# A change to a kernel

A Trainium2 kernel in raw Bass. Each change is traced through the code before it is run; then its result is given, and at the end why.

## The inputs

From the reference program:

~~~python
kernel_name = 'mk_recurrent_d1_jaxref_r4_062429'
_drawn_inputs = setup_inputs
def setup_inputs(seed: int=0):
    np.random.seed(seed)
    _w = jnp.asarray
    def _L0_attn_setup():
        import jax, jax.numpy as jnp
        import numpy as np
        DIM = 256
        NUM_HEADS = 16
        DIM_HEAD = DIM // NUM_HEADS
        NORM = DIM_HEAD ** (-0.5)
        key = jax.random.key(seed)
        k0, k1, k2, k3 = jax.random.split(key, 4)
        B, N = (2, 512)
        x = jax.random.normal(k0, (B, N, DIM), dtype=jnp.float32)
        Wq = jax.random.normal(k1, (NUM_HEADS, DIM_HEAD, DIM_HEAD), dtype=jnp.float32) * DIM_HEAD ** (-0.5)
        Wp = jax.random.normal(k2, (DIM, DIM), dtype=jnp.float32) * DIM ** (-0.5)
        bp = jax.random.normal(k3, (DIM,), dtype=jnp.float32) * 0.01
        return {'x': x, 'Wq': Wq, 'Wp': Wp, 'bp': bp}
    _L0_attn_in = _L0_attn_setup()
    def _L0_ffn_setup():
        import jax, jax.numpy as jnp
        import numpy as np
        import math
        BETA = 0.9
        THRESHOLD = 1.0
        NUM_STEPS = 5
        ALPHA = 2.0
        @jax.custom_vjp
        def spike_fn(u):
            return (u > 0).astype(u.dtype)
        def _spike_fwd(u):
            return (spike_fn(u), u)
        def _spike_bwd(u, g):
            s = jnp.pi / 2.0 * ALPHA * u
            return (g * (ALPHA / 2.0) / (1.0 + s * s),)
        spike_fn.defvjp(_spike_fwd, _spike_bwd)
        key = jax.random.key(seed)
        k1, k2, k3 = jax.random.split(key, 3)
        n_embd = 256
        x = jax.random.normal(k1, (4, 512, n_embd), dtype=jnp.float32)
        W_fc = jax.random.normal(k2, (4 * n_embd, n_embd), dtype=jnp.float32) / math.sqrt(n_embd)
        W_proj = jax.random.normal(k3, (n_embd, 4 * n_embd), dtype=jnp.float32) / math.sqrt(4 * n_embd)
        return {'x': x, 'W_fc': W_fc, 'W_proj': W_proj}
    _L0_ffn_in = _L0_ffn_setup()
    _d = {'L0_attn_x': _L0_attn_in['x'], 'L0_attn_Wq': _L0_attn_in['Wq'], 'L0_attn_Wp': _L0_attn_in['Wp'], 'L0_attn_bp': _L0_attn_in['bp'], 'L0_ffn_W_fc': _L0_ffn_in['W_fc'], 'L0_ffn_W_proj': _L0_ffn_in['W_proj']}
    _x0 = _d['L0_attn_x']
    _d['L0_attn_x'] = jax.random.normal(jax.random.fold_in(jax.random.key(seed), 1), (16, 1024, 256), dtype=_x0.dtype)
    del _x0
    return _d
def setup_inputs(seed=0):
    import zlib
    import numpy as np
    out = dict(_drawn_inputs(seed))
    spreads = {}
    factors = {'L0_attn_bp': 8.0}
    for name, (base, spread) in spreads.items():
        noise = np.random.default_rng([zlib.crc32(name.encode()), seed]).standard_normal(out[name].shape)
        drawn = base * np.exp(spread * noise) if base else spread * noise
        out[name] = jnp.asarray(drawn.astype(out[name].dtype))
    for name, factor in factors.items():
        out[name] = (out[name] * factor).astype(out[name].dtype)
    return out
~~~

## The kernel

This version passes the check below. Parts that the changes do not touch are left out, as marked.

~~~python
from contextlib import ExitStack
from concourse import mybir
FP32 = mybir.dt.float32
FP16 = mybir.dt.float16
BF16 = mybir.dt.bfloat16
INT32 = mybir.dt.int32
ALU = mybir.AluOpType
ACT = mybir.ActivationFunctionType
AX = mybir.AxisListType
B, N, D = 16, 1024, 256
H, DH = 16, 16
F = 4 * D
P = 128
TT = N // P
KD = D // P
KF = F // P
HALF = 512
NH = N // HALF
G = 4
NG = H // G
UNITS = NH * NG
STEPS = UNITS * TT
STRIP = P // G
ROUND = 2
LAG = 7
BLOCKS = {0: 3, 3: 4, 7: 3, 10: 3, 13: 3}
SHARE = [3, 4, 3, 3, 3]
TURNS = [(2 * TT * unit + at, length) for unit in range(UNITS) for at, length in BLOCKS.items()]
LAP = 2
BASES = (0, 64)
ROWS = 64 + 49
LN_EPS = 1e-5
BETA, THRESHOLD, SPIKE_STEPS = 0.9, 1.0, 5
QS = 1024.0
SCORE_SCALE = 4.0 / (QS * QS)
TWO_CROW = 0x6C006C00
CROW = 4096.0
SHIFT = 15.5
R2MAX = 130.0
XS = 1024.0
WS = 4096.0
HS = 64.0
RS = 1024.0
WMAX = 15.0
# ... lines 45 to 47 left out
    def count(y):
        mem, spikes = np.float32(0), 0
        for _ in range(SPIKE_STEPS):
            reset = np.float32(mem - np.float32(THRESHOLD) > 0)
            mem = np.float32(np.float32(np.float32(BETA) * mem) + y) - reset * np.float32(THRESHOLD)
            spikes += int(mem - np.float32(THRESHOLD) > 0)
        return spikes
# ... lines 55 to 62 left out
FC, Y, PROJ, XT, Q, C = "fc", "y", "proj", "xt", "q", "c"
COUNT = {FC: KF * NH, Y: TT // 2, PROJ: TT // 2, XT: KD * NH, Q: KD * NH, C: NH}
PREP = [(XT, k) for k in range(4)] + [(Q, k) for k in range(4)] + [(C, k) for k in range(2)]
TAIL = [(PROJ, k) for k in range(2, 4)]
BANK = {FC: [k % KF % 3 for k in range(16)], Y: [1, 2, 1, 2], PROJ: [2, 0, 2, 0], XT: [0, 0, 2, 0], Q: [1, 2, 0, 0], C: [1, 2]}
TERMS = ((0, 0), (0, 1), (1, 0))
PIECES = {FC: 6, Y: 48, PROJ: 12}
COLUMNS = {FC: 2, Y: 1, PROJ: 1}
PLAIN = [(XT, 2, 0, 0), (XT, 3, 1, 0), (Q, 0, 2, 0), (Q, 1, 3, 0), (Q, 2, 4, 0), (Q, 3, 4, -1), (C, 0, 5, 0), (C, 1, 6, 0)]
def prep_groups(exact):
    return [group for group in PREP if not (exact and group[0] == C)]
def prep_bank(n):
    return n % 3
def stretches(first, last):
    return (0, 0, 12, 29, 40) if first else (0, 9, 18, 27, 36) if last else (0, 9, 20, 30, 40)
def streams(first, last):
    early = [[(0, FC, k) for k in range(1, 8)] + [(-1, PROJ, 2), (-1, PROJ, 3)],
             [(0, FC, k) for k in range(8)] + [(-1, PROJ, 2)]]
    second = [[(0, Y, 0), (0, FC, 8), (0, Y, 1)], [(-1, PROJ, 3), (0, Y, 1), (0, Y, 0)]]
    if first:
        early = [[], []]
        second = [[(0, Y, 0), (0, Y, 1), (0, FC, 8)], [(0, Y, 1), (0, Y, 0), None]]
    return [(early, [12] * 9), (second, [48, 48, 12] if first else [60, 48]),
            ([[(0, FC, k) for k in range(9, 16)] + [(0, PROJ, 0), (0, PROJ, 1)], [(0, FC, k) for k in range(8, 16)] + [(0, PROJ, 0)]], [12] * 9),
            ([[(0, Y, 2), None if last else (1, FC, 0), (0, Y, 3)], [(0, PROJ, 1), (0, Y, 3), (0, Y, 2)]], [60, 48])]
def slot_starts(begin, end, lengths):
    share = [SHARE[i % len(BLOCKS)] for i in range(begin, end)]
    at, slot, starts = 0, begin, []
    for n, length in enumerate(lengths):
        upto = max(slot + 1, begin + round((at + length) / sum(lengths) * (end - begin)))
        own = share[slot - begin:upto - begin]
        starts += [(at + length * sum(own[:i]) / sum(own), slot + i) for i in range(upto - slot)]
        at, slot = at + length, upto
    return starts
def plan(first, last, exact):
    slots, ends = [[] for _ in TURNS], {}
    begins = stretches(first, last)
    for n, (pair, lengths) in enumerate(streams(first, last)):
        if not pair[0]:
            continue
        starts = slot_starts(begins[n], begins[n + 1], lengths)
        pieces = []
        for rows, groups in enumerate(pair):
            at = 0
            for group in groups:
                if group is None:
                    at += 12
                    continue
                kind = group[1]
                for i in range(PIECES[kind]):
                    pieces.append((at, rows, group, i))
                    at += COLUMNS[kind]
        opened = {pair[1][0]} if n != 1 or not first else set()
        for at, rows, group, i in sorted(pieces):
            kind = group[1]
            slot = [index for start, index in starts if start <= at + 1e-6][-1]
            own = [other for other in pieces if other[2] == group]
            later = group in opened or any(other[0] < at - COLUMNS[kind] * i for other in own if other[1] != rows)
            if exact:
                if i == PIECES[kind] - 1 and later:
                    slots[slot].append(group + (None, 0, True, True))
            else:
                slots[slot].append(group + (rows, i, not later, later))
            if i == PIECES[kind] - 1 and later:
                ends[group] = slot + 0.99
        if last:
            continue
        whole = []
        if n == 1:
            whole = [(XT, k, (8 if first else 11) + k) for k in range(2)]
        if n == 2:
            at = [[index for start, index in starts if 12 * half - 1e-6 <= start < 12 * half + 12 - 1e-6] for half in range(9)]
            whole = [(kind, k, at[half][which]) for kind, k, half, which in PLAIN]
        for kind, k, slot in whole:
            if not (exact and kind == C):
                slots[slot].append((1, kind, k, None, 0, True, True))
                ends[(1, kind, k)] = slot + 0.98
    if exact:
        for pieces in slots:
            pieces.sort(key=lambda piece: piece[2] if piece[1] == Y else 0)
    ahead = [(0, FC, k) for k in range(KF)] if first else []
    for group in ahead:
        ends[group] = -1.0 + 0.1 * group[2]
    return ahead, slots, ends
def placed(first, last, at):
    usual, own = stretches(False, False), stretches(first, last)
    n = max(n for n in range(4) if usual[n] <= at)
    return own[n] + (at - usual[n]) * (own[n + 1] - own[n]) / (usual[n + 1] - usual[n])
# ... lines 151 to 155 left out
        self.q_out = sem(f"{way}_q_out")
# ... lines 157 to 160 left out
        self.xhi_set = sem(f"{way}_xhi_set")
# ... lines 162 to 170 left out
        self.qhi_set = sem(f"{way}_qhi_set")
# ... lines 172 to 188 left out
        self.sq_set = sem(f"{way}_sq_set")
# ... lines 190 to 197 left out
        self.pe_done = {kind: sem(f"{way}_pe_{kind}") for kind in COUNT}
def build(nc, x, wq_t, wq_e, wp_s, bp, wfc_t, wfc_rows, wproj_t, consts, q_scratch, c_scratch, q_own_scratch,
# ... lines 200 to 204 left out
    with ctx:
        def sb(name, shape, dtype):
            return ctx.enter_context(nc.sbuf_tensor(name, shape, dtype))
        def sem(name):
            return ctx.enter_context(nc.semaphore(name))
# ... lines 210 to 226 left out
        q_hi = sb("q_hi", [P, KD, N], FP16)
# ... lines 228 to 235 left out
        NE = 4 * ROUND
# ... lines 237 to 245 left out
        def halves(tensor):
            flat = tensor[:, :, :].rearrange("p a b -> p (a b)").bitcast(FP16)
            return flat.rearrange("p (s a b) -> p s a b", s=2, a=tensor.shape[1])
        w_fc16, w_proj16, w_p16, h_t16, scaled_t16 = (halves(t) for t in (w_fc, w_proj, w_p, h_t, acc_t))
        xn_t16 = [halves(t) for t in xn_t]
# ... lines 251 to 264 left out
        scores = [ctx.enter_context(nc.psum_tensor(f"scores{i}", [P, 2, HALF], FP32)) for i in range(2)]
        acc = ctx.enter_context(nc.psum_tensor("acc", [P, HALF], FP32))
        aux = [ctx.enter_context(nc.psum_tensor(f"aux{i}", [P, HALF], FP32)) for i in range(3)]
# ... lines 268 to 283 left out
        bounded, general = Signals(sem, "bounded"), Signals(sem, "general")
        def wait(eng, semaphore, value):
            if not (isinstance(value, int) and value <= 0):
                eng.wait_ge(semaphore, value)
        def wait_apart(eng, semaphore, value):
            wait(eng, semaphore, value)
            eng.nop(nofuse=True)
        def emptied(s, kind, b, k):
            return {FC: (s.fc_taken, b * 16 + (k + 1)), Y: (s.y_set, b * 4 + (k + 1)), PROJ: (s.s_set, b * 4 + (k + 1)),
                    XT: (s.xnt_set, b * 4 + (k + 1)), Q: (s.qlo_set, b * 4 + (k + 1)), C: (s.c_set, b * 2 + (k + 1))}[kind]
        block = ctx.enter_context(nc.Block())
        def batches(eng, body):
            body(0, 0, True, False)
            with nc.Fori(1, B - LAP, LAP, engines=(eng.engine,), hint_back_edge=True) as b:
                for n in range(LAP):
                    body(b + n, (1 + n) % 2, False, False)
            body(B - 1, (B - 1) % 2, False, True)
        def in_general(eng, run):
            eng.wait_ge(bounded.out_done, B * 32)
            eng.wait_ge(flag_set, 1)
            beyond = eng.value_load(flag[0:1, 0:1], min_val=0, max_val=1)
            with eng.If(beyond > 0):
                run(general, True)
        @block.sync
        def _(sp):
# ... lines 309 to 321 left out
            def run(s, exact):
                stack_loads = 16 * (4 if exact else 14)
                def load_x(b):
                    wait_apart(sp, s.pe_done[XT], b * 4)
                    wait_apart(sp, s.vones_set, b * 4)
                    sp.dma_start(x_tok[:, :, :], x_v[b, :, :, :]).then_inc(s.x_in, 16)
                def store_q(b):
# ... lines 329 to 331 left out
                    if exact:
                        for k in range(KD):
                            sp.dma_start(q_own_scratch[8 * k:8 * k + 8, :, :], q_own[:, k, :]).then_inc(s.q_out, 16)
                        wait_apart(sp, s.q_out, b * 32 + 32)
                        return
                    for part, q in enumerate((q_hi, q_lo)):
                        for k in range(KD):
                            sp.dma_start(q_scratch[8 * k:8 * k + 8, part, :, :], q[:, k, :]).then_inc(s.q_out, 16)
                    sp.wait_ge(s.c_set, b * 2 + 2)
                    sp.dma_start(c_scratch, c_row[:, :]).then_inc(s.c_out, 16)
                    wait_apart(sp, s.q_out, b * 64 + 64)
                    wait_apart(sp, s.c_out, b * 16 + 16)
                def load_stack(b, g):
# ... lines 345 to 360 left out
                def store_out(b, half):
                    sp.wait_ge(s.comb_set, b * 4 + (2 * half + 2))
                    sp.dma_start(out_v[b, :, 4 * half:4 * half + 4, :], x_out[:, :, :]).then_inc(s.out_done, 16)
                def load_again(b, half):
                    wait(sp, s.out_done, b * 32 + 16 * half)
                    sp.dma_start(x_out[:, :, :], x_v[b, :, 4 * half:4 * half + 4, :]).then_inc(s.x_again, 16)
                def place_max(b):
                    sp.wait_ge(s.max_set, b * 129 + 129)
                    sp.dma_start(max_scratch, row_max_t).then_inc(s.max_out, 16)
                    wait_apart(sp, s.max_out, b * 16 + 16)
                    wait(sp, s.scored, b * 128)
                    for half in range(NH):
                        for odd, base in enumerate(BASES):
                            sp.dma_start(q_rows[half][base + 32:base + 33, :, :],
                                         max_scratch.rearrange("(a i w s t) n -> w s a i (t n)", a=1, w=2, i=H // 2, s=NH)[odd, half]) \
                                .then_inc(s.max_in, 16)
                def load_checks():
                    sp.wait_ge(s.pe_done[XT], B * 4)
                    sp.wait_ge(s.vones_set, B * 4)
                    sp.dma_start(fc_rows[:, :, :], wfc_rows.rearrange("(k p) d -> p k d", p=P)).then_inc(checks_in, 16)
                    sp.dma_start(proj_again[:, :, :], wproj_t).then_inc(checks_in, 16)
                def collect_bound():
                    sp.wait_ge(used_set, 12)
                    sp.dma_start(bound_scratch, used_most[:, :]).then_inc(flag_out, 16)
                    sp.wait_ge(flag_out, 16)
                    sp.dma_start(used_all, bound_scratch.rearrange("p a -> a p")).then_inc(flag_in, 16)
# ... lines 387 to 393 left out
                for g in range(NG):
                    load_stack(0, g)
                def body(b, parity, first, last):
                    if exact:
                        place_max(b)
# ... lines 399 to 423 left out
        def _(pe):
            def run(s, exact):
                def product(out, a, b, first=True, last=True):
                    for n, (x, y) in enumerate(TERMS):
                        ins = nc.tensor.matmul(out, a(x), b(y), start=first and n == 0, stop=last and n == 2)
                    return ins
                def half_piece(b, parity, kind, k, rows, i, begins, ends, bank):
                    here = slice(64 * rows, 64 * rows + 64)
                    x, y = TERMS[i % 3]
# ... lines 433 to 451 left out
                def half_ready(b, kind, k):
                    return s.half_done[kind], b * COUNT[kind] + (k + 1 - (KF if kind == FC else 0))
                def whole_group(b, parity, kind, k, bank):
                    half = k // KF if kind == FC else k // 2
                    cols = slice(half * HALF, (half + 1) * HALF)
# ... lines 457 to 497 left out
                    else:
                        pe.wait_ge(s.sq_set, b * 4 + (2 * k + 2))
                        for chunk in range(KD):
                            ins = nc.tensor.matmul(bank[0:H, :], head_sum[:, chunk, :], q_sq[:, chunk, k * HALF:(k + 1) * HALF],
                                                   start=chunk == 0, stop=chunk == KD - 1)
                    ins.then_inc(s.pe_done[kind], 1)
                def sums(b, at, upto):
                    while at < upto:
# ... lines 506 to 509 left out
                        if j == 0 and low == 0:
                            wait(pe, s.acct_set, b * 8 + unit)
                            if half == 0:
                                pe.wait_ge(s.vones_set, b * 4 + (g + 1))
# ... lines 514 to 538 left out
                def score(bank, head, half, j):
                    base, at = BASES[head % 2], head // 2
                    if not exact:
                        return nc.tensor.matmul(bank, key_stack[base:base + 49, at, j * P:(j + 1) * P],
                                                query_stack[base:base + 49, at, half * HALF:(half + 1) * HALF], start=True, stop=True)
                    nc.tensor.matmul(bank, q_rows[j // 4][base:base + DH, at, j % 4 * P:(j % 4 + 1) * P],
                                     q_rows[half][base:base + DH, at, :], start=True, stop=False)
                    return nc.tensor.matmul(bank, pick_max[base:base + 33, :], q_rows[half][base:base + 33, at, :], start=False, stop=True)
                def score_tile(b, tile):
                    unit, j = tile // (2 * TT), tile // 2 % TT
                    half, g = unit // NG, unit % NG
                    if tile % (2 * TT) == 0 and half == 0 and not exact:
                        pe.wait_ge(s.stack_in[g], b * 224 + 224)
                    wait(pe, s.exp_done, b * 128 + (tile - 1))
                    for n in range(2):
                        ins = score(scores[tile % 2][:, n, :], G * g + 2 * (tile % 2) + n, half, j)
                    ins.then_inc(s.scored, 1)
# ... lines 556 to 575 left out
                if exact:
                    pe.wait_ge(fold_again, 1)
                def body(b, parity, first, last):
                    ahead, slots, _ = plan(first, last, exact)
                    if exact:
                        wait(pe, s.exp_done, b * 128)
                        row_maxima(b)
                    if first:
# ... lines 584 to 588 left out
                    def bank_free(group):
                        offset, kind, k = group
                        bank = BANK[kind][k]
                        before, of, which = holder[bank]
                        pe.wait_ge(*emptied(s, of, b + before, which))
                        holder[bank] = group
                        return aux[bank]
                    def side(piece):
# ... lines 597 to 607 left out
                        if ends and i == 0:
                            pe.wait_ge(*half_ready(b + offset, kind, k))
                        ins = half_piece(b + offset, (parity + offset) % 2, kind, k, rows, i, begins, ends, bank)
                        if ends and i == PIECES[kind] - 1:
                            ins.then_inc(s.pe_done[kind], 1)
                        if begins and i == PIECES[kind] - 1:
                            ins.then_inc(s.half_done[kind], 1)
# ... lines 615 to 627 left out
                        score_tile(b, at + 1)
                        early = len(pieces) if length == 3 else len(pieces) * 3 // 5
                        for piece in pieces[:early]:
                            side(piece)
                        score_tile(b, at + 2)
                        for piece in pieces[early:]:
                            side(piece)
                        if length == 4:
                            score_tile(b, at + 3)
                batches(pe, body)
                sums(B - 1, 2 * STEPS - LAG, 2 * STEPS)
                for (kind, k), free in zip(TAIL, ((s.y_set, B * 4), (s.s_set, (B - 1) * 4 + 2))):
                    pe.wait_ge(*free)
                    whole_group(B - 1, (B - 1) % 2, kind, k, aux[BANK[kind][k]])
            run(bounded, False)
            in_general(pe, run)
        @block.scalar
        def _(act):
            def run(s, exact):
                def x_hi(k, bank):
                    chunk, half = k % 2, k // 2
                    act.wait_ge(s.pe_done[XT], k + 1)
                    nc.scalar.activation(xn_t16[0][:, 0, chunk, half * HALF:(half + 1) * HALF], bank[:, :], ACT.Copy,
                                         scale=XS).then_inc(s.xhi_set, 1)
                def tanh(b, k):
                    act.wait_ge(s.cnt_link, b * 20 + (k + 1) * 5)
                    nc.scalar.activation(y_sb[:, k % 2, :], cnt[:, k, :], ACT.Tanh, scale=0.5 / SPIKE_STEPS).then_inc(s.th_set, 1)
                if not exact:
                    act.wait_ge(wq_in, H * 16)
                    nc.scalar.activation(w_q16[:, 0, :, :], w_q[:, :, :], ACT.Copy, scale=WS).then_inc(wq_split, 1)
                if not exact:
                    for k in range(4):
                        x_hi(k, aux[prep_bank(k)])
                if not exact:
                    act.wait_ge(fc_staged, 16)
                    nc.scalar.activation(w_fc16[:, 0, :, :], fc_stage, ACT.Copy, scale=WS).then_inc(fc_split, 1)
                else:
                    act.wait_ge(folded, 2)
                    nc.scalar.activation(w_p[:, :, :], fold_bank, ACT.Copy).then_inc(fold_again, 1)
                def relu_ahead(k):
                    act.wait_ge(s.pe_done[FC], k + 1)
                    wait(act, s.h_set, k - 1)
                    nc.scalar.activation(r[:, k % 2, :], aux[BANK[FC][k]][:, :], ACT.Relu, scale=HS ** 0.5 / (XS * WS)).then_inc(s.relu_set, 1)
                if not exact:
                    act.wait_ge(folded, 1)
                    nc.scalar.activation(w_p16[:, 0, :, :], fold_bank, ACT.Copy, scale=WS).then_inc(wp_split, 1)
                    for k in range(KF):
                        relu_ahead(k)
                        if k == 1:
                            act.wait_ge(proj_staged, 16)
                            nc.scalar.activation(w_proj16[:, 0, :, :], proj_stage, ACT.Copy, scale=WS).then_inc(proj_split, 1)
                def body(b, parity, first, last):
                    tasks = [(0, 30), (1, 35)]
                    if not first:
                        tasks = [(-2, 4), (-1, 17)] + tasks
                    after = [(k, int(placed(first, last, turn))) for k, turn in tasks]
                    for turn, (at, length) in enumerate(TURNS):
                        for tile in range(at, at + length):
                            act.wait_ge(s.scored, b * 128 + (tile + 1))
                            wait(act, s.pv_done, b * 128 + (2 * ((tile - NE) // 2) + 2))
                            nc.scalar.activation(e[:, tile % NE, :, :], scores[tile % 2][:, :, :], ACT.Exp,
                                                 scale=4.0 if exact else SCORE_SCALE).then_inc(s.exp_done, 1)
                        for k, when in after:
                            if when == turn:
                                tanh(b - (k < 0), k % 4)
                batches(act, body)
                for k in range(2, 4):
                    tanh(B - 1, k)
            run(bounded, False)
            in_general(act, run)
        @block.vector
        def _(dve):
            nc.vector.memset(w_q[:, :, :], 0.0).then_inc(w_set, 1)
            nc.vector.memset(w_fold[:, :, :], 0.0).then_inc(w_set, 1)
            nc.vector.memset(minus_half[:, :], -0.5).then_inc(w_set, 1)
            nc.vector.memset(key_row[0], TWO_CROW).then_inc(key_row_set, 1)
            dve.wait_ge(const_in, 16)
            nc.vector.tensor_copy(head_sum[:, :, :], const[:, P:P + KD * H].rearrange("p (k h) -> p k h", k=KD)).then_inc(w_set, 1)
            nc.vector.memset(c_min[:, :], 0.0).then_inc(c_init, 1)
            nc.vector.memset(used[:, :], 0.0).then_inc(used_set, 1)
            def run(s, exact):
                def ln_stats(b, t):
                    if t == 0:
                        dve.wait_ge(s.x_in, b * 16 + 16)
                        wait(dve, s.xn_set, b * 8)
                    nc.vector.bn_stats(stats[:, t, :], x_tok[:, t, :]).then_inc(s.stat_set, 1)
                    if t == TT - 1:
                        wait_apart(dve, s.rstd_set, b)
                        wait_apart(dve, s.stat_set, b * 8 + 8)
                        for u in range(TT):
                            nc.vector.bn_aggr(mean_var[:, u, :], stats[:, u, :]).then_inc(s.aggr_set, 1)
                def ln_apply(b, t):
                    dve.wait_ge(s.rstd_set, b + 1)
                    nc.vector.tensor_scalar(x_tok[:, t, :], x_tok[:, t, :], mean_var[:, t, 0:1], rstd[:, t:t + 1],
                                            ALU.subtract, ALU.mult).then_inc(s.xn_set, 1)
                def q_split(b, k, bank):
                    chunk, half = k % 2, k // 2
                    cols = slice(half * HALF, (half + 1) * HALF)
                    dve.wait_ge(s.pe_done[Q], b * 4 + (k + 1))
                    if exact:
                        wait(dve, s.q_out, b * 32)
                        nc.vector.tensor_scalar(q_own[:, chunk, cols], bank[:, :], 1.0, None, ALU.mult).then_inc(s.qlo_set, 1)
                        return
                    wait(dve, s.q_out, b * 64)
                    wait(dve, s.sq_set, b * 4)
                    nc.vector.tensor_scalar(q_hi[:, chunk, cols], bank[:, :], QS / (XS * WS), None, ALU.mult).then_inc(s.qhi_set, 1)
                    dve.wait_ge(s.qhi_set, b * 4 + (k + 1))
                    nc.vector.scalar_tensor_tensor(q_lo[:, chunk, cols], bank[:, :], QS / (XS * WS), q_hi[:, chunk, cols],
                                                   ALU.mult, ALU.subtract).then_inc(s.qlo_set, 1)
                def c_rows(b, k, bank):
                    dve.wait_ge(s.pe_done[C], b * 2 + (k + 1))
                    wait(dve, s.c_out, b * 16)
                    wait(dve, s.min_set, b * 2)
                    nc.vector.tensor_scalar(c_row[:, k * HALF:(k + 1) * HALF], bank[0:H, :], -1.0 / CROW,
                                            -SHIFT * QS * QS / CROW, ALU.mult, ALU.add).then_inc(s.c_set, 1)
                    if k == NH - 1:
                        dve.wait_ge(s.c_set, b * 2 + 2)
                        nc.vector.tensor_reduce(c_min[:, 1:2], c_row[:, :], AX.X, ALU.min).then_inc(s.min_set, 1)
                        dve.wait_ge(s.min_set, b * 2 + 1)
                        nc.vector.tensor_tensor(c_min[:, 0:1], c_min[:, 0:1], c_min[:, 1:2], ALU.min).then_inc(s.min_set, 1)
                def x_split(b, parity, k, bank):
                    chunk, half = k % 2, k // 2
                    cols = slice(half * HALF, (half + 1) * HALF)
                    wait(dve, s.pe_done[FC], (b - 1) * 16)
                    dve.wait_ge(s.pe_done[XT], b * 4 + (k + 1))
                    if exact:
                        nc.vector.tensor_scalar(xn_t[parity][:, chunk, cols], bank[:, :], 1.0, None, ALU.mult).then_inc(s.xnt_set, 1)
                        return
                    nc.vector.tensor_scalar(xn_t16[parity][:, 0, chunk, cols], bank[:, :], XS, None, ALU.mult).then_inc(s.xhi_set, 1)
                    x_lo(b, parity, k, bank)
                def x_lo(b, parity, k, bank):
                    chunk, half = k % 2, k // 2
                    cols = slice(half * HALF, (half + 1) * HALF)
                    dve.wait_ge(s.xhi_set, b * 4 + (k + 1))
                    nc.vector.scalar_tensor_tensor(xn_t16[parity][:, 1, chunk, cols], bank[:, :], XS, xn_t16[parity][:, 0, chunk, cols],
                                                   ALU.mult, ALU.subtract).then_inc(s.xnt_set, 1)
                def y_out(b, k, bank):
                    wait(dve, s.gate_set, b * 4 + (k - 1))
                    dve.wait_ge(s.pe_done[Y], b * 4 + (2 * (k // 2) + 2))
                    nc.vector.tensor_scalar(y_sb[:, k % 2, :], bank[:, :], 1.0 if exact else 1.0 / (HS * WS), None, ALU.mult) \
                        .then_inc(s.y_set, 1)
                def split_lo(w16, stage, split):
                    dve.wait_ge(split, 1)
                    nc.vector.scalar_tensor_tensor(w16[:, 1, :, :], stage, WS, w16[:, 0, :, :],
                                                   ALU.mult, ALU.subtract).then_inc(split, 1)
                    dve.wait_ge(split, 2)
                def split_fold():
                    split_lo(w_p16, fold_bank, wp_split)
                    nc.vector.tensor_reduce(fold_range[:, 0:1], fold_bank, AX.XY, ALU.max).then_inc(used_set, 1)
                    nc.vector.tensor_reduce(fold_range[:, 1:2], fold_bank, AX.XY, ALU.min).then_inc(wp_split, 1)
                def relu(b, k, bank, ahead):
                    if not ahead:
                        dve.wait_ge(s.pe_done[FC], b * 16 + (k + 1))
                        wait(dve, s.h_set, b * 16 + (k - 1))
                        nc.vector.tensor_scalar(r[:, k % 2, :], bank[:, :], 0.0, 1.0 if exact else HS ** 0.5 / (XS * WS),
                                                ALU.max, ALU.mult).then_inc(s.relu_set, 1)
                    if exact:
                        return
                    wait(dve, s.pe_done[Y], b * 4 + (2 * (k // KF)))
                    dve.wait_ge(s.relu_set, b * 16 + (k + 1))
                    nc.vector.scalar_tensor_tensor(h_t16[:, 0, k % KF, :], bank[:, :], HS ** 0.5 / (XS * WS), r[:, k % 2, :],
                                                   ALU.mult, ALU.mult).then_inc(s.hhi_set, 1)
                def spikes(b, k, levels):
                    if levels[0] == 0:
                        dve.wait_ge(s.y_set, b * 4 + (k + 1))
                    link = b * 20 + k * 5
                    for n in levels:
                        if n == 0:
                            nc.vector.tensor_scalar(cnt[:, k, :], y_sb[:, k % 2, :], thresholds[0], None, ALU.is_ge).then_inc(s.cnt_link, 1)
                            continue
                        dve.wait_ge(s.cnt_link, link + n)
                        nc.vector.scalar_tensor_tensor(cnt[:, k, :], y_sb[:, k % 2, :], thresholds[n], cnt[:, k, :],
                                                       ALU.is_ge, ALU.add).then_inc(s.cnt_link, 1)
                def gate(b, k):
                    dve.wait_ge(s.th_set, b * 4 + (k + 1))
                    nc.vector.scalar_tensor_tensor(cnt[:, k, :], y_sb[:, k % 2, :], 1.0, cnt[:, k, :], ALU.add, ALU.mult).then_inc(s.gate_set, 1)
                def take_sums(b, unit):
                    wait(dve, s.scaled_set, b * 8 + unit)
                    if unit % 2 == 0:
                        wait(dve, s.res_set, b * 8 + unit)
                    dve.wait_ge(s.pv_done, b * 128 + (unit + 1) * 2 * TT)
                    nc.vector.transpose(acc_t[:, :, :].rearrange("p c r -> p (c r)"), acc[:, :]).then_inc(s.acct_set, 1)
                def normalise(b, unit):
                    own, sums = (slice(DH, STRIP), 0) if unit % 2 else (slice(0, DH), DH)
                    dve.wait_ge(s.acct_set, b * 8 + (unit + 1))
                    nc.vector.reciprocal(recip[:, :, :], acc_t[:, :, sums:sums + 1]).then_inc(s.recip_set, 1)
                    dve.wait_ge(s.recip_set, b * 8 + (unit + 1))
                    nc.vector.tensor_tensor(scaled_t[:, :, own], acc_t[:, :, own],
                                            recip[:, :, :].broadcast_to((P, HALF // STRIP, DH)), ALU.mult).then_inc(s.scaled_set, 1)
                def split_sums(b, pair):
                    wait(dve, s.pe_done[PROJ], (b - 1) * 4 + (2 * (pair // 2) + 2))
                    dve.wait_ge(s.scaled_set, b * 8 + (2 * pair + 2))
                    if exact:
                        nc.vector.transpose(res[:, pair // 2, pair % 2, :],
                                            scaled_t[:, :, :].rearrange("p c r -> p (c r)")).then_inc(s.res_set, 2)
                        return
                    nc.vector.tensor_scalar(scaled_t16[:, 0, :, :], scaled_t[:, :, :], RS, None, ALU.mult).then_inc(s.split_set, 1)
                    dve.wait_ge(s.split_set, b * 8 + (2 * pair + 1))
                    nc.vector.scalar_tensor_tensor(scaled_t16[:, 1, :, :], scaled_t[:, :, :], RS, scaled_t16[:, 0, :, :],
                                                   ALU.mult, ALU.subtract).then_inc(s.split_set, 1)
                def turn_sums(b, pair):
                    if exact:
                        return
                    dve.wait_ge(s.split_set, b * 8 + (2 * pair + 2))
                    for x in range(2):
                        nc.vector.transpose(res16[:, x, pair // 2, pair % 2, :],
                                            scaled_t16[:, x, :, :].rearrange("p c r -> p (c r)")).then_inc(s.res_set, 1)
                def add_bias(b, k, bank):
                    dve.wait_ge(s.pe_done[PROJ], b * 4 + (k + 1))
                    wait(dve, s.comb_set, b * 4 + k)
                    for t in range(2):
                        here = slice(t * D, (t + 1) * D)
                        if exact:
                            ins = nc.vector.tensor_tensor(s_b[:, here], bank[:, here], b_p[:, :], ALU.add)
                        else:
                            ins = nc.vector.scalar_tensor_tensor(s_b[:, here], bank[:, here], 1.0 / (RS * WS), b_p[:, :], ALU.mult, ALU.add)
                    ins.then_inc(s.s_set, 1)
                def combine(b, k):
                    dve.wait_ge(s.s_set, b * 4 + (k + 1))
                    dve.wait_ge(s.gate_set, b * 4 + (k + 1))
                    nc.vector.scalar_tensor_tensor(s_b[:, :], s_b[:, :], 0.5 / SPIKE_STEPS, cnt[:, k, :],
                                                   ALU.mult, ALU.mult).then_inc(s.comb_link, 1)
                    dve.wait_ge(s.comb_link, b * 4 + (k + 1))
                    dve.wait_ge(s.x_again, b * 32 + 16 * (k // 2 + 1))
                    tiles = slice(2 * (k % 2), 2 * (k % 2) + 2)
                    nc.vector.tensor_tensor(x_out[:, tiles, :], s_b[:, :].rearrange("p (t d) -> p t d", t=2),
                                            x_out[:, tiles, :], ALU.add).then_inc(s.comb_set, 1)
                def row_maxima(b):
                    wait(dve, s.max_t, b)
                    for i in range(H * TT):
                        dve.wait_ge(s.max_scored, b * 128 + (i + 1))
                        nc.vector.tensor_reduce(row_max[:, i // TT, i % TT:i % TT + 1],
                                                scores[i % 2][:, :, :].rearrange("p a n -> p (a n)"), AX.X, ALU.max) \
                            .then_inc(s.max_set, 1)
                    dve.wait_ge(s.max_t, b + 1)
                    wait(dve, s.max_out, b * 16)
                    nc.vector.tensor_scalar(row_max_t, scores[0][:, 0, 0:P], -1.0, None, ALU.mult).then_inc(s.max_set, 1)
                def reduce_bounds():
                    dve.wait_ge(squared, 3)
# ... lines 867 to 869 left out
                    dve.wait_ge(wp_split, 3)
                    nc.vector.scalar_tensor_tensor(used[:, 3:4], fold_range[:, 1:2], -1.0, fold_range[:, 0:1], ALU.mult, ALU.max).then_inc(used_set, 1)
                    dve.wait_ge(used_set, 6)
                    nc.vector.tensor_reduce(used[:, 0:1], row_norms[:, :], AX.X, ALU.max).then_inc(used_set, 1)
                    dve.wait_ge(used_set, 7)
                    nc.vector.tensor_scalar(used[:, 0:1], used[:, 0:1], 1.0 / W2MAX, None, ALU.mult).then_inc(used_set, 1)
                    nc.vector.tensor_scalar(used[:, 1:3], used[:, 1:3], 1.0 / (WMAX * WMAX), None, ALU.mult).then_inc(used_set, 1)
                    nc.vector.tensor_scalar(used[:, 3:4], used[:, 3:4], 1.0 / WMAX, None, ALU.mult).then_inc(used_set, 1)
                    dve.wait_ge(s.min_set, B * 2)
                    nc.vector.tensor_scalar(used[0:H, 4:5], c_min[:, 0:1], -CROW / (QS * QS * (R2MAX + SHIFT)), None, ALU.mult) \
# ... lines 880 to 882 left out
                def set_flag():
                    dve.wait_ge(flag_in, 16)
                    nc.vector.tensor_reduce(used_all[:, 0:1], used_all, AX.X, ALU.max).then_inc(flag_part, 1)
                    dve.wait_ge(flag_part, 1)
                    nc.vector.tensor_scalar(flag[:, :], used_all[:, 0:1], 1.0, None, ALU.is_gt).then_inc(flag_set, 1)
                if exact:
                    for base in BASES:
                        for stack in q_rows:
                            nc.vector.memset(stack[base:base + 33, :, :], 0.0).then_inc(cleared, 1)
                    nc.vector.memset(pick_max, 0.0).then_inc(cleared, 1)
                    dve.wait_ge(cleared, 5)
                    for base in BASES:
                        nc.vector.memset(pick_max[base + 32:base + 33, :], 1.0).then_inc(cleared, 1)
                for t in range(TT):
                    ln_stats(0, t)
                for t in range(TT):
                    ln_apply(0, t)
                if not exact:
                    dve.wait_ge(wq_split, 1)
                    nc.vector.scalar_tensor_tensor(w_q16[:, 1, :, :], w_q[:, :, :], WS, w_q16[:, 0, :, :],
                                                   ALU.mult, ALU.subtract).then_inc(wq_split, 1)
                for n, (kind, k) in enumerate(prep_groups(exact)):
                    bank = aux[prep_bank(n)]
                    if kind == XT and exact:
                        x_split(0, 0, k, bank)
                    if kind == XT and not exact:
                        x_lo(0, 0, k, bank)
                    if kind == Q:
                        q_split(0, k, bank)
                    if kind == C:
                        dve.wait_ge(c_init, 1)
                        c_rows(0, k, bank)
                if not exact:
                    split_lo(w_fc16, fc_stage, fc_split)
                def body(b, parity, first, last):
                    _, _, ends = plan(first, last, exact)
                    if exact:
                        row_maxima(b)
                    tasks = []
                    def usual(at):
                        return placed(first, last, at)
                    for (offset, kind, k), at in ends.items():
                        bank = aux[BANK[kind][k]]
                        if kind == FC:
                            tasks.append((at, relu, (b, k, bank, first and not exact and k < KF)))
                        if kind == Y and (last or k < 2):
                            tasks.append((at + 0.001 * k, y_out, (b, k, bank)))
                        if kind == PROJ:
                            tasks.append((usual(31.9) if offset == 0 and k == 1 else at + 0.005, add_bias, (b + offset, k, bank)))
                        if kind == XT:
                            tasks.append((at, x_split, (b + 1, 1 - parity, k, bank)))
                        if kind == Q:
                            tasks.append((at, q_split, (b + 1, k, bank)))
                        if kind == C:
                            tasks.append((at, c_rows, (b + 1, k, bank)))
                    if not first:
                        for k in range(2, 4):
                            tasks.append((0.001 * k, y_out, (b - 1, k, aux[BANK[Y][k]])))
                        tasks += [(usual(at), task, args) for at, task, args in (
                            (0.3, spikes, (b - 1, 2, (0, 1))), (3.3, spikes, (b - 1, 2, (2, 3, 4))), (5.6, gate, (b - 1, 2)),
                            (14.6, spikes, (b - 1, 3, (0, 1))), (15.6, spikes, (b - 1, 3, (2, 3, 4))), (18.6, gate, (b - 1, 3)),
                            (9.6, combine, (b - 1, 2)), (19.2, combine, (b - 1, 3)))]
                    tasks += [(usual(at), task, args) for at, task, args in (
                        (28.3, spikes, (b, 0, (0, 1))), (29.3, spikes, (b, 0, (2, 3, 4))), (31.7, gate, (b, 0)),
                        (32.3, spikes, (b, 1, (0, 1))), (33.3, spikes, (b, 1, (2, 3, 4))), (36.7, gate, (b, 1)),
                        (31.8, combine, (b, 0)), (36.8, combine, (b, 1)))]
                    if last:
                        for k in range(2, 4):
                            tasks.append((36.6 + (k - 2), spikes, (b, k, range(SPIKE_STEPS))))
                    if not last:
                        (stats_at, stats_by), (apply_at, apply_by) = ((2.0, 0.4), (5.4, 0.35)) if first else ((4.4, 0.55), (9.3, 0.5))
                        for t in range(TT):
                            tasks.append((stats_at + stats_by * t, ln_stats, (b + 1, t)))
                            tasks.append((apply_at + apply_by * t, ln_apply, (b + 1, t)))
                    elif not exact:
                        tasks.append((usual(17.0), reduce_bounds, ()))
                        tasks.append((usual(24.0), set_flag, ()))
# ... lines 960 to 962 left out
                    for unit in range(-1, UNITS - 1):
                        of, which = (b, unit) if unit >= 0 else (b - 1, UNITS - 1)
                        at = len(BLOCKS) * (unit + 1) + 1.4
                        if unit >= 0 or not first:
                            tasks.append((at, take_sums, (of, which)))
                            tasks.append((at + 0.01, normalise, (of, which)))
                            if which % 2:
                                wait_for = {-1: 1.1, 1: 0.8, 3: 3.4 if not last else 1.0, 5: 2.3}[unit]
                                tasks.append((at + wait_for, split_sums, (of, which // 2)))
                                tasks.append((at + wait_for + 0.01, turn_sums, (of, which // 2)))
                    for _, task, args in sorted(tasks, key=lambda task: task[0]):
                        task(*args)
# ... lines 975 to 987 left out
        def _(pool):
# ... lines 989 to 992 left out
            def run(s, exact):
                def inv_std(b):
                    wait(pool, s.xn_set, b * 8)
                    wait_apart(pool, s.aggr_set, b * 8 + 8)
                    nc.gpsimd.tensor_scalar(var_eps[:, :], mean_var[:, :, 1], LN_EPS, None, ALU.add).then_inc(s.veps_set, 1)
                    pool.wait_ge(s.veps_set, b + 1)
                    nc.gpsimd.tensor_tensor(rstd[:, :], var_eps[:, :], minus_half[:, :], ALU.pow).then_inc(s.rstd_set, 1)
                def square_q(b, k):
                    chunk, half = k % 2, k // 2
                    cols = slice(half * HALF, (half + 1) * HALF)
                    pool.wait_ge(s.qhi_set, b * 4 + (k + 1))
                    wait(pool, s.pe_done[C], b * 2)
                    nc.gpsimd.tensor_tensor(q_sq[:, chunk, cols], q_hi[:, chunk, cols], q_hi[:, chunk, cols], ALU.mult).then_inc(s.sq_set, 1)
                def place_v(b, g):
                    wait(pool, s.pv_done, (b - 1) * 128 + (NG + g + 1) * 2 * TT)
                    wait_apart(pool, s.xn_set, b * 8 + 8)
                    at = 16 * (g % 2)
                    nc.gpsimd.tensor_copy(v_ones[:, :, G * g:G * g + G, at:at + DH],
                                          x_tok[:, :, G * g * DH:(G * g + G) * DH].rearrange("p t (h e) -> p t h e", h=G)).then_inc(s.vones_set, 1)
                def square_h(b, k):
                    f = k % KF
                    pool.wait_ge(s.relu_set, b * 16 + (k + 1))
                    wait(pool, s.pe_done[Y], b * 4 + (2 * (k // KF)))
                    tile = r[:, k % 2, :]
                    if exact:
                        nc.gpsimd.tensor_tensor(h_t[:, f, :], tile, tile, ALU.mult).then_inc(s.h_set, 1)
                        return
                    wait(pool, s.h_set, b * 16 + k)
                    nc.gpsimd.tensor_tensor(r_squared[:, :], tile, tile, ALU.mult).then_inc(s.rsq_set, 1)
                    pool.wait_ge(s.hhi_set, b * 16 + (k + 1))
                    pool.wait_ge(s.rsq_set, b * 16 + (k + 1))
                    nc.gpsimd.tensor_tensor(h_t16[:, 1, f, :], r_squared[:, :], h_t16[:, 0, f, :], ALU.subtract).then_inc(s.h_set, 1)
                def square_weights():
                    pool.wait_ge(checks_in, 2 * 16)
                    pool.wait_ge(s.q_out, B * 64)
                    pool.wait_ge(s.sq_set, B * 4)
                    for squares, w in ((fc_rows[:, :, :], fc_rows[:, :, :]), (proj_again[:, :, :], proj_again[:, :, :]),
                                       (wq_squares, w_q[:, :, :].rearrange("p k f -> p (k f)"))):
                        nc.gpsimd.tensor_tensor(squares, w, w, ALU.mult).then_inc(squared, 1)
                pool.wait_ge(w_set, 3)
                inv_std(0)
# ... lines 1034 to 1036 left out
                for g in range(NG):
                    place_v(0, g)
                def body(b, parity, first, last):
                    _, _, ends = plan(first, last, exact)
                    tasks = []
# ... lines 1042 to 1056 left out
def kernel(L0_attn_x, L0_attn_Wq, L0_attn_Wp, L0_attn_bp, L0_ffn_W_fc, L0_ffn_W_proj):
# ... lines 1058 to 1077 left out
    args = {k: nc.dram_tensor(k, v.shape, FP32, kind="ExternalInput").ap() for k, v in arrays.items()}
    q_scratch = nc.dram_tensor("q_scratch", (H, 2, DH, N), FP16, kind="Internal").ap()
    c_scratch = nc.dram_tensor("c_scratch", (H, N), FP16, kind="Internal").ap()
    q_own_scratch = nc.dram_tensor("q_own_scratch", (H, DH, N), FP32, kind="Internal").ap()
    max_scratch = nc.dram_tensor("max_scratch", (P, P), FP32, kind="Internal").ap()
    bound_scratch = nc.dram_tensor("bound_scratch", (P, 1), FP32, kind="Internal").ap()
    out = nc.dram_tensor("out", (B, N, D), FP32, kind="ExternalOutput").ap()
# ... lines 1085 to 1089 left out
~~~

## The check

Each version is built for the chip and then run in the instruction-level simulator with its race detector on. The run must end, and the outputs must be finite and agree with the reference within bounds. A version can fail by a data race, a semaphore race, a deadlock, NaN or inf, wrong values, a read of memory that it has not written, or a refusal by the build. The simulator fills memory that was never written with NaN and refuses most reads of bytes that still belong to an earlier tile.

## Change 1, to the kernel above

~~~diff
--- before.py
+++ after.py
@@ -649,6 +649,19 @@
                     act.wait_ge(s.pe_done[XT], k + 1)
                     nc.scalar.activation(xn_t16[0][:, 0, chunk, half * HALF:(half + 1) * HALF], bank[:, :], ACT.Copy,
                                          scale=XS).then_inc(s.xhi_set, 1)
+                def x_hi_next(b, parity, k, bank):
+                    chunk, half = k % 2, k // 2
+                    wait(act, s.pe_done[FC], (b - 1) * 16)
+                    act.wait_ge(s.pe_done[XT], b * 4 + (k + 1))
+                    nc.scalar.activation(xn_t16[parity][:, 0, chunk, half * HALF:(half + 1) * HALF], bank[:, :], ACT.Copy,
+                                         scale=XS).then_inc(s.xhi_set, 1)
+                def q_hi_next(b, k, bank):
+                    chunk, half = k % 2, k // 2
+                    act.wait_ge(s.q_out, b * 64)
+                    act.wait_ge(s.sq_set, b * 4)
+                    act.wait_ge(s.pe_done[Q], b * 4 + (k + 1))
+                    nc.scalar.activation(q_hi[:, chunk, half * HALF:(half + 1) * HALF], bank[:, :], ACT.Copy,
+                                         scale=QS / (XS * WS)).then_inc(s.qhi_set, 1)
                 def tanh(b, k):
                     act.wait_ge(s.cnt_link, b * 20 + (k + 1) * 5)
                     nc.scalar.activation(y_sb[:, k % 2, :], cnt[:, k, :], ACT.Tanh, scale=0.5 / SPIKE_STEPS).then_inc(s.th_set, 1)
@@ -681,12 +694,18 @@
                     if not first:
                         tasks = [(-2, 4), (-1, 17)] + tasks
                     after = [(k, int(placed(first, last, turn))) for k, turn in tasks]
+                    _, _, ends = plan(first, last, exact)
                     for turn, (at, length) in enumerate(TURNS):
                         for tile in range(at, at + length):
                             act.wait_ge(s.scored, b * 128 + (tile + 1))
                             wait(act, s.pv_done, b * 128 + (2 * ((tile - NE) // 2) + 2))
                             nc.scalar.activation(e[:, tile % NE, :, :], scores[tile % 2][:, :, :], ACT.Exp,
                                                  scale=4.0 if exact else SCORE_SCALE).then_inc(s.exp_done, 1)
+                        for (offset, kind, k), end in ends.items():
+                            if not exact and int(end) == turn and kind == XT:
+                                x_hi_next(b + 1, 1 - parity, k, aux[BANK[kind][k]])
+                            if not exact and int(end) == turn and kind == Q:
+                                q_hi_next(b + 1, k, aux[BANK[kind][k]])
                         for k, when in after:
                             if when == turn:
                                 tanh(b - (k < 0), k % 4)
@@ -720,17 +739,19 @@
                     dve.wait_ge(s.rstd_set, b + 1)
                     nc.vector.tensor_scalar(x_tok[:, t, :], x_tok[:, t, :], mean_var[:, t, 0:1], rstd[:, t:t + 1],
                                             ALU.subtract, ALU.mult).then_inc(s.xn_set, 1)
-                def q_split(b, k, bank):
+                def q_split(b, k, bank, first):
                     chunk, half = k % 2, k // 2
                     cols = slice(half * HALF, (half + 1) * HALF)
-                    dve.wait_ge(s.pe_done[Q], b * 4 + (k + 1))
                     if exact:
+                        dve.wait_ge(s.pe_done[Q], b * 4 + (k + 1))
                         wait(dve, s.q_out, b * 32)
                         nc.vector.tensor_scalar(q_own[:, chunk, cols], bank[:, :], 1.0, None, ALU.mult).then_inc(s.qlo_set, 1)
                         return
-                    wait(dve, s.q_out, b * 64)
-                    wait(dve, s.sq_set, b * 4)
-                    nc.vector.tensor_scalar(q_hi[:, chunk, cols], bank[:, :], QS / (XS * WS), None, ALU.mult).then_inc(s.qhi_set, 1)
+                    if first:
+                        dve.wait_ge(s.pe_done[Q], k + 1)
+                        nc.vector.tensor_scalar(q_hi[:, chunk, cols], bank[:, :], QS / (XS * WS), None, ALU.mult).then_inc(s.qhi_set, 1)
+                    else:
+                        wait(dve, s.q_out, b * 64)
                     dve.wait_ge(s.qhi_set, b * 4 + (k + 1))
                     nc.vector.scalar_tensor_tensor(q_lo[:, chunk, cols], bank[:, :], QS / (XS * WS), q_hi[:, chunk, cols],
                                                    ALU.mult, ALU.subtract).then_inc(s.qlo_set, 1)
@@ -748,12 +769,11 @@
                 def x_split(b, parity, k, bank):
                     chunk, half = k % 2, k // 2
                     cols = slice(half * HALF, (half + 1) * HALF)
-                    wait(dve, s.pe_done[FC], (b - 1) * 16)
-                    dve.wait_ge(s.pe_done[XT], b * 4 + (k + 1))
                     if exact:
+                        wait(dve, s.pe_done[FC], (b - 1) * 16)
+                        dve.wait_ge(s.pe_done[XT], b * 4 + (k + 1))
                         nc.vector.tensor_scalar(xn_t[parity][:, chunk, cols], bank[:, :], 1.0, None, ALU.mult).then_inc(s.xnt_set, 1)
                         return
-                    nc.vector.tensor_scalar(xn_t16[parity][:, 0, chunk, cols], bank[:, :], XS, None, ALU.mult).then_inc(s.xhi_set, 1)
                     x_lo(b, parity, k, bank)
                 def x_lo(b, parity, k, bank):
                     chunk, half = k % 2, k // 2
@@ -908,7 +928,7 @@
                     if kind == XT and not exact:
                         x_lo(0, 0, k, bank)
                     if kind == Q:
-                        q_split(0, k, bank)
+                        q_split(0, k, bank, True)
                     if kind == C:
                         dve.wait_ge(c_init, 1)
                         c_rows(0, k, bank)
@@ -932,7 +952,7 @@
                         if kind == XT:
                             tasks.append((at, x_split, (b + 1, 1 - parity, k, bank)))
                         if kind == Q:
-                            tasks.append((at, q_split, (b + 1, k, bank)))
+                            tasks.append((at, q_split, (b + 1, k, bank, False)))
                         if kind == C:
                             tasks.append((at, c_rows, (b + 1, k, bank)))
                     if not first:
~~~

### Trace

1. The diff, hunk by hunk.
- ACT gains `x_hi_next`, which reads an aux bank, writes the high half of `xn_t16[parity]` and increments `xhi_set`.
- ACT gains `q_hi_next`, which reads an aux bank, writes `q_hi` and increments `qhi_set`.
- ACT's `body` computes `ends` and, after the Exp loop of a turn, calls these two for groups with `int(end) == turn` (bounded run only).
- DVE's `q_split` takes `first`. Outside the first use it drops, in the bounded run, its `pe_done[Q]` and `sq_set` waits and the write of `q_hi`.
- DVE's `x_split` drops its `pe_done[FC]` and `pe_done[XT]` waits and its high write in the bounded run. The exact run keeps both waits.
- The two `q_split` call sites pass True and False.

2. Operand legality. ACT reads fp32 PSUM and writes fp16 SBUF, with a Copy and an immediate scale. The Trainium skill (PSUM page) allows ScalarE to read PSUM, and the existing `x_hi` has the same form. `aux`, `BANK` and `plan` are all in scope. Legal.

3. Can DVE's x_lo run too early without its two waits? It waits `xhi_set >= b*4 + (k+1)`. ACT posts that increment only after `pe_done[FC] >= (b-1)*16` and `pe_done[XT] >= b*4+(k+1)`. The increment sits on the ACTIVATE itself, so the order carries through. Batch 0 keeps `x_hi`, values 1..4, and batch 1 continues at 5, all by ACT. Closed by `dve.wait_ge(s.xhi_set, ...)`.

4. `qhi_set` now has two incrementing engines: DVE for 1..4, ACT from 5. Could ACT's increment meet a wait meant for DVE's? ACT first passes `act.wait_ge(s.sq_set, b * 4)`, with b = 1 giving 4. Pool's fourth square needs `qhi_set >= 4`, so every DVE increment has landed. No mix-up.

5. Overwrite of `q_hi`. Its readers are the store DMAs and Pool's `square_q`. ACT waits `q_out >= b*64` and `sq_set >= b*4`. `q_lo` on DVE keeps `wait(dve, s.q_out, b * 64)`. Ordered.

6. PSUM collision between the ACT read and the DVE read of one aux bank: DVE starts after `xhi_set` or `qhi_set`. PE's next group in the bank waits `xnt_set` or `qlo_set` from DVE, by `emptied`. No overlap.

7. Progress. ACT's high copy now comes after all Exps of the turn. What does PE do before the last score of a turn? The lines are `early = len(pieces) if length == 3 else len(pieces) * 3 // 5`, then `side(piece)` for the early ones, then `score_tile(b, at + 2)`. For length 3 every piece precedes the last score tile. For length 4 every piece precedes `score_tile(b, at + 3)`. So ACT's copy at turn t needs all pieces of slot t to have been issued. That is harmless unless a piece in slot t itself needs a copy of slot t, meaning two groups in one slot that share a bank.

8. XT 0 and XT 1 both use bank 0. They sit in slots 11 and 12, or 8 and 9 in the first batch. At slot 12 PE waits for `xnt_set` of XT 0, whose ACT copy is at turn 11, after Exps of tiles 35..38, already scored. DVE's `take_sums` of unit 1 at 11.4 needs PV up to tile 31. The tail call `sums(B - 1, 2 * STEPS - LAG, ...)` suggests slot 11 covers up to 38+1-7 = 32. The body line itself is left out, but nothing there shows a cycle.

9. Q 2 and Q 3: `Q: [1, 2, 0, 0]`, both bank 0. `PLAIN` places them at `(Q, 2, 4, 0)` and `(Q, 3, 4, -1)`, the first and last slot of half 4. For a middle batch, `stretches` gives 20..30, ten slots over nine lengths of 12. Boundaries are round(10n/9): 1, 2, 3, 4, 6, 7, 8, 9, 10. Half 4 has slots 24 and 25, so Q 2 is at 24 and Q 3 at 25. Separate slots, no cycle.

10. The first batch: stretches (0, 0, 12, 29, 40), so n = 2 runs from 12 to 29, seventeen slots. Boundaries are round(17n/9): 1.89 to 2, 3.78 to 4, 5.67 to 6, 7.56 to 8, 9.44 to 9, 11.33 to 11, and on. Half 3 holds slots 18 and 19. Half 4 holds only slot 20, since `range(upto - slot)` is 21 - 20 = 1. Its start is 48, and half 5 starts at 60. Hence `at[4] == [20]`, `at[4][0]` and `at[4][-1]` are both 20, and Q 2 and Q 3 of batch 1 share slot 20.

11. Follow slot 20 at b = 0. `TURNS[20]` is unit 4, at = 64, length 3: tiles 64, 65, 66. All pieces go before `score_tile(0, 66)`. Among them Q 2 is appended, then Q 3. Q 3 takes bank 0, whose holder is Q 2. `bank_free` waits `emptied(s, Q, 1, 2)`, that is `qlo_set >= 1*4+3 = 7`. The body of `side` is partly left out. However, `bank_free` is the printed bank guard, and overwriting Q 2's bank before its evacuation would be wrong in any case.

12. Who raises `qlo_set` to 7? DVE's `q_split(1, 2, bank, False)`, after `dve.wait_ge(s.qhi_set, 7)`. Who raises `qhi_set` to 7? ACT's `q_hi_next(1, 2, ...)`, since `int(20.98) == 20`, after the tile loop of turn 20. That loop includes `act.wait_ge(s.scored, 67)` for tile 66. Who raises `scored` to 67? PE's `score_tile(0, 66)`, which stands behind Q 3 in PE's in-order stream. The cycle is PE (`qlo_set` 7), DVE (`qhi_set` 7), ACT (`scored` 67), PE. Before the change DVE made `q_hi` itself after `pe_done[Q]`, so ACT was not in the loop.

13. Could another path supply `qhi_set` 7? DVE's own increments stop at 4, and ACT's Q 0 and Q 1 copies at turns 16 and 18 bring 5 and 6. Nothing else increments it. The cycle does not depend on timing.

14. Remaining places. ACT's `q_out >= (b+1)*64` is met long before, because scoring unit 3 needed `stack_in`, loaded after the store. The exact run skips the ACT additions and keeps its waits. Neither adds a fault.

15. Weighing. Data ordering and semaphore ownership hold. The one fault is the three-engine cycle in slot 20 of the first batch, met on every schedule. The forecast is a hang there. The residual doubt is the unseen part of `side`.

Verdict before the run: it deadlocks (chance of passing: 4 in 100).

### Result

The version deadlocked.

~~~text
DeadlockException: Deadlock detected!
simulate(): machine quiescent with 6 timeline(s) still parked — deadlock:
  Core 0: DVE waits for ACT, ACT waits for PE, PE waits for DVE.
  The program has branches, so an instruction said to be still to come may never run.
  Core 0: DVE is stuck at I-20504 (TensorScalarPtr, kernel.py:756): bounded_qhi_set (Sem142) is 6 and must be >= 7. ACT I-16127 (Activation, kernel.py:663) would add 1, but comes 3 instructions after I-16122, where ACT is stuck; 9 more instructions would add to it.
  Core 0: ACT is stuck at I-16122 (EventSemaphore, just before kernel.py:702): bounded_scored (Sem130) is 66 and must be >= 67. PE I-1802 (Matmult, kernel.py:542) would add 1, but comes 5 instructions after I-1796, where PE is stuck; 445 more instructions would add to it.
  Core 0: PE is stuck at I-1796 (EventSemaphore, just before kernel.py:428): bounded_qlo_set (Sem143) is 6 and must be >= 7. DVE I-20504 (TensorScalarPtr, kernel.py:756) would add 1, but DVE is stuck at it; 9 more instructions would add to it.
  Core 0: SP is stuck at I-174 (EventSemaphore, just after kernel.py:366): bounded_qlo_set (Sem143) is 6 and must be >= 8. DVE I-20504 (TensorScalarPtr, kernel.py:756) would add 1, but DVE is stuck at it; 9 more instructions would add to it.
  Core 0: PL is stuck at I-25124 (EventSemaphore, just before kernel.py:1025): bounded_qhi_set (Sem142) is 6 and must be >= 7. ACT I-16127 (Activation, kernel.py:663) would add 1, but comes 3 instructions after I-16122, where ACT is stuck; 9 more instructions would add to it.
~~~

## Trying a fix

Step 12 found this cycle: DVE lacks `bounded_qhi_set` 7 (has 6), ACT `bounded_scored` 67 (has 66), PE `bounded_qlo_set` 7 (has 6). Q 2's copy must precede ACT's wait for tile 66; moving it before every turn's last tile keeps banks and slots.

~~~diff
--- before.py
+++ after.py
@@ -698,13 +698,14 @@
                     for turn, (at, length) in enumerate(TURNS):
                         for tile in range(at, at + length):
+                            for (offset, kind, k), end in ends.items():
+                                due = not exact and int(end) == turn and tile == at + length - 1
+                                if due and kind == XT:
+                                    x_hi_next(b + 1, 1 - parity, k, aux[BANK[kind][k]])
+                                if due and kind == Q:
+                                    q_hi_next(b + 1, k, aux[BANK[kind][k]])
                             act.wait_ge(s.scored, b * 128 + (tile + 1))
                             wait(act, s.pv_done, b * 128 + (2 * ((tile - NE) // 2) + 2))
                             nc.scalar.activation(e[:, tile % NE, :, :], scores[tile % 2][:, :, :], ACT.Exp,
                                                  scale=4.0 if exact else SCORE_SCALE).then_inc(s.exp_done, 1)
-                        for (offset, kind, k), end in ends.items():
-                            if not exact and int(end) == turn and kind == XT:
-                                x_hi_next(b + 1, 1 - parity, k, aux[BANK[kind][k]])
-                            if not exact and int(end) == turn and kind == Q:
-                                q_hi_next(b + 1, k, aux[BANK[kind][k]])
                         for k, when in after:
                             if when == turn:
~~~

ACT had passed tile 65 when it stuck, so the copy of Q 2 can run there; `qhi_set` 7 frees DVE, `qlo_set` 7 frees PE, and Q 3 follows alike before tile 66. In every turn all side pieces precede the last score, so the copies await nothing that needs the last Exp. The counts are unchanged. A hidden race around the copies, or an unseen wait in the left-out lines of `side`, is the remaining risk, and looks small. Chance of passing: 88 in 100.

The patched version passed the check.

The run confirms the cure: the check ends with agreeing outputs (not run on a chip). It tested both kinds of moved copy together, so `x_hi_next` alone is not proven to need the move; by the trace's slots, the copy of Q 2 in the first batch does. Nothing in slot 20 needs the copy of Q 3. Given up: in every turn with a copy, the last Exp now waits behind it, losing that freedom of order. A narrower mend, moving the copy of Q 2 alone, was not tried.

## Why change 1 failed

An in-order engine may not place a copy behind a wait whose increment needs that copy first. Before the change, DVE's evacuation of the bank waited for PE's product and, by `q_out` and `sq_set`, for stores and squares of the batch before. None of these needs the score of tile 66, so sharing a slot was harmless. The waits are ordinary semaphore waits in each engine's own stream, so by the code a chip would hang too (not run). The Trainium skill page on debugging hangs names an unsatisfiable set of waits as a cause.

The trace in hindsight. The verdict was right, for the reported cause. Steps 10 to 12 decided it, and they hold. Step 5 is false in one detail: DVE's `scalar_tensor_tensor` for `q_lo` also reads `q_hi`. Its conclusion stands, because that instruction raises `qlo_set`, SP waits for `qlo_set` (the message shows it parked there), and ACT waits for `q_out`, which the store DMAs raise.

Step 7 is too narrow where it says "meaning two groups in one slot that share a bank": a group could also need a copy through its data, as the C product does by `sq_set`, which Pool raises only after `qhi_set`. The cycle found is of the kind that it named.

Step 8 took the lag between scores and sums from the tail call, with the body line left out; the failing run got past that point in the first batch. Step 11 relied on `bank_free` being called by the partly left out `side`; the message bears out that wait. Step 14 relied on the left-out load of the stack; the patched version ran to the end, later batches included, without a hang there.

To carry over. When one half of a bank's evacuation moves to another in-order engine, check every slot, the first batch's squeezed slots included, for a group that needs the moved copy, through a shared bank or through its data: the copy must not stand behind a wait that the producer meets only after that group.
